# A change to a kernel

A Trainium2 kernel in raw Bass. Each change is traced through the code before it is run; then its result is given, and at the end why.

## The inputs

From the reference program:

~~~python
kernel_name = 'mk_vit_tower_d1_tok_img1024_r4_8afc2c'
~~~

The reference program's inputs, by name, type and shape:

~~~text
x: float32 [64, 3, 96, 96]
L0_tok_ln1_w: float32 [768]
L0_tok_ln1_b: float32 [768]
L0_tok_lin_w: float32 [768, 256]
L0_tok_lin_b: float32 [256]
L0_tok_ln2_w: float32 [256]
L0_tok_ln2_b: float32 [256]
L0_tok_pos_embedding: float32 [1, 37, 256]
L0_tok_cls_token: float32 [1, 1, 256]
L0_attn_Wq: float32 [256, 256]
L0_attn_bq: float32 [256]
L0_attn_Wk: float32 [256, 256]
L0_attn_bk: float32 [256]
L0_attn_Wv: float32 [256, 256]
L0_attn_bv: float32 [256]
L0_attn_Wo: float32 [256, 256]
L0_attn_bo: float32 [256]
L0_ffn_Wg: float32 [256, 1024]
L0_ffn_bg: float32 [1024]
L0_ffn_Wu: float32 [256, 1024]
L0_ffn_bu: float32 [1024]
L0_ffn_Wd: float32 [1024, 256]
L0_ffn_bd: float32 [256]
L0_ffn_Wq: float32 [256, 512]
L0_ffn_keys: float32 [4, 64, 2, 64]
L0_ffn_down_embed: float32 [1024, 256]
L0_ffn_up_embed: float32 [1024, 256]
~~~

## The kernel

This version passes the check below. Parts that the changes do not touch are left out, as marked.

~~~python
from contextlib import ExitStack
import concourse.bass as bass
from concourse import mybir
F32 = mybir.dt.float32
F32R = mybir.dt.float32r
BF16 = mybir.dt.bfloat16
ALU = mybir.AluOpType
ACT = mybir.ActivationFunctionType
AX = mybir.AxisListType.X
B, CH, IMG, P = 64, 3, 96, 16
NP_ = (IMG // P) ** 2
S = NP_ + 1
PD = P * P * CH
D = 256
H, DK = 16, 16
G = 3
R = G * S
C = R + 1
NA = -(-B // G)
KP = PD // 128
KD = D // 128
HC = H // KD
HB = H // 4
N = B * S
NB = -(-N // 128)
F = 1024
KF = F // 128
PH, NK, RET = 4, 64, 64
NE = 1024
XR = NE // NK
T8 = 8
EPS = 1e-5
BIG = 65536.0
def late(t, n):
    return not isinstance(t, int) or t >= n
def steps(engine, body, n, ahead, behind):
    first = -ahead
    lo = 4
    hi = n - ahead
    hi -= (hi - lo) % 2
    for t in range(first, lo):
        body(t // 2, t % 2, lambda k, t=t: 0 <= t + k < n)
    with engine.Fori(lo // 2, hi // 2) as j:
        for u in (0, 1):
            body(j, u, lambda k: True)
    for t in range(hi, n + behind):
        body(t // 2, t % 2, lambda k, t=t: 0 <= t + k < n)
def tile_at(j, u, k):
    q = u + k
    return 2 * j + q, j + q // 2, q % 2
def vit_tower(nc, I, out, h1_dram):
    with ExitStack() as ctx:
        def sb(name, shape, dt=F32):
            return ctx.enter_context(nc.sbuf_tensor(name, shape, dt))
        def sem(name):
            return ctx.enter_context(nc.semaphore(name))
# ... lines 57 to 113 left out
        pos_zero = sem("pos_zero")
        phase_a_ready = sem("phase_a_ready")
        h1_stored = [sem("h1_stored0"), sem("h1_stored1")]
        h_loaded = [sem("h_loaded0"), sem("h_loaded1")]
        simw_ps = sem("simw_ps")
        simw_ready = sem("simw_ready")
        stf = sb("stf", [128, 2, 6])
        mvf = sb("mvf", [128, 2, 2])
        vef = sb("vef", [128, 1])
        rstdf = sb("rstdf", [128, 2])
        hf = sb("hf", [128, D])
        hfT = sb("hfT", [128, KD, 128])
        hfT_hi = sb("hfT_hi", [128, KD, 128], F32R)
        hfT_lo = sb("hfT_lo", [128, KD, 128], F32R)
        sims = sb("sims", [128, 2, 2, PH, NK])
        def ps(name, shape):
            return ctx.enter_context(nc.psum_tensor(name, shape, F32))
        ps_x = ps("ps_x", [128, 512])
        ps_yl = ps("ps_yl", [128, 2, 512])
        ps_y = ps_yl[:, 0, :]
        ps_l = ps_yl[:, 1, :]
        ps_o = ps("ps_o", [128, 512])
        ps_s = ps("ps_s", [128, 4, 512])
        ps_m, ps_e, ps_out = ps_x, ps_yl, ps_o
        ps_g = ps_s[:, 0:2, :]
        ps_u = ps_s[:, 2:4, :]
        names = ("stf_ready mvf_ready vef_ready rstdf_ready hf_ready hxb_ready hfT_ps hfT_ready hi_ready lo_ready "
                 "sim_ps sims_ready e_ps e_tanh gate_ps up_ps gate_ready gate_t_ready up_ready "
                 "silu_ready top_ready grid_ready best_ready rel_ready negm_ready erel_ready z_ready "
                 "rz_ready pair_ready exp_ready epair_ready picked_ready act_ready hid_ready "
                 "coef_ready half_ready sum_ready coefT_ps wT_ready out_ps res_ready "
                 "const_ready neg_mean_ready shift_ready stored0 stored1").split()
        q = {n: sem("b_" + n) for n in names}
        def by_feature(pe, ps, w, ms):
            for m in ms:
                for k in range(KD):
                    i = pe.matmul(ps[:, m // 4, (m % 4) * 128:(m % 4 + 1) * 128],
                                  w[:, k, m * 128:(m + 1) * 128], hfT[:, k, :], start=k == 0, stop=k == KD - 1)
            return i
        def sim_products(pe):
            for k in range(KD):
                pe.matmul(ps_m[:, :], hfT_hi[:, k, :], simw_lo[:, k, :], start=k == 0, stop=False)
                pe.matmul(ps_m[:, :], hfT_hi[:, k, :], simw_hi[:, k, :], start=False, stop=False)
                i = pe.matmul(ps_m[:, :], hfT_lo[:, k, :], simw_hi[:, k, :], start=False, stop=k == KD - 1)
            return i
        with ExitStack() as ca:
            def sa(name, shape, dt=F32):
                return ca.enter_context(nc.sbuf_tensor(name, shape, dt))
            lin_f = sa("lin_f", [128, KP, D])
            lin_hi = sa("lin_hi", [128, KP, D], F32R)
            lin_lo = sa("lin_lo", [128, KP, D], F32R)
            xin = sa("xin", [C, 2, PD])
            xn = sa("xn", [C, 2, PD])
            st1 = sa("st1", [C, 2, 12])
            st2 = sa("st2", [C, 2, 6])
            st3 = sa("st3", [C, 2, 6])
            mv1 = sa("mv1", [C, 2, 2])
            mv2 = sa("mv2", [C, 2, 2])
            mv3 = sa("mv3", [C, 2, 2])
            ve = sa("ve", [C, 3, 1])
            rstd = sa("rstd", [C, 3, 2])
# ... lines 175 to 200 left out
            x_loaded = [ctx.enter_context(nc.semaphore(f"x_loaded{u}")) for u in (0, 1)]
# ... lines 202 to 207 left out
            ve_ready = [ctx.enter_context(nc.semaphore(f"ve_ready{k}")) for k in range(3)]
# ... lines 209 to 275 left out
                def load_x(t, j, u):
                    if late(t, 2):
                        sp.wait_ge(xn_ready, t - 1)
                    sp.dma_start(xin[:, u, :], I["x"][t, :, :]).then_inc(x_loaded[u], 16)
                def store(t, j, u):
                    sp.wait_ge(h1_ready, t + 1)
                    if isinstance(t, int) and t == NA - 1:
                        new = B - (NA - 1) * G
                        sp.dma_start(h1_dram[(B - new) * S:B * S, :],
                                     h1[R - new * S:R, u, :]).then_inc(h1_stored[u], 16)
                    else:
                        sp.dma_start(h1_dram[bass.ds(t * R, R), :], h1[0:R, u, :]).then_inc(h1_stored[u], 16)
                def body(j, u, has):
                    if has(4) and late(tile_at(j, u, 4)[0], 4):
                        load_x(*tile_at(j, u, 4))
                    if has(-1):
                        store(*tile_at(j, u, -1))
                    if has(1) and not has(2):
                        for v in (0, 1):
                            sp.wait_ge(h1_stored[v], 16 * (2 - v))
                        for v in (0, 1):
                            sp.dma_start(hx[:, v, :], h1_dram[v * 128:(v + 1) * 128, :]).then_inc(h_loaded[v], 16)
# ... lines 298 to 332 left out
                def make_rstd(k, t, var, dst):
                    pool.tensor_tensor(ve[:, k, :], var, eps[0:C, :], ALU.add).then_inc(ve_ready[k], 1)
                    pool.wait_ge(ve_ready[k], t + 1)
                    return pool.tensor_tensor(dst, ve[:, k, :], mhalf[0:C, :], ALU.pow)
# ... lines 337 to 384 left out
            def _(dve):
                dve.memset(v_aug[:, :, :, :], 1.0).then_inc(heads_ready, 1)
                def fold_gain():
                    dve.wait_ge(w_lin, n_loads_lin)
                    dve.tensor_tensor(lin_f[:, :, :], lin_w[:, :, :],
                                      ln1_w[:, :].unsqueeze(2).to_broadcast([128, KP, D]),
                                      ALU.mult).then_inc(fold_ready, 1)
                    dve.wait_ge(lin_hi_ready, 1)
                    dve.tensor_tensor(lin_lo[:, :, :], lin_f[:, :, :], lin_hi[:, :, :],
                                      ALU.subtract).then_inc(lin_lo_ready, 1)
                def bf16_masks():
                    dve.wait_ge(w_a, n_loads_a)
                    dve.tensor_copy(mask_b[:, :], mask_f[:, :]).then_inc(mask_ready, 1)
                def fold_bias():
                    bf16_masks()
                    dve.wait_ge(bias_ps, 1)
                    dve.tensor_tensor(lin_bias[:, :], ps_o[0:C, 0:D], lin_bias[:, :], ALU.add).then_inc(bias_ready, 1)
                    dve.wait_ge(bias_ready, 1)
                def positions():
                    dve.wait_ge(w_b, n_loads_rows)
                    dve.tensor_tensor(pos_add[:, :], pos_add[:, :], pos[:, :], ALU.add).then_inc(pos_ready, 1)
                    dve.wait_ge(pos_ready, 1)
                def head_masks():
                    dve.wait_ge(w_a, n_loads_a)
                    dve.tensor_copy(headmask_b[:, :, :],
                                    headmask[:, :].unsqueeze(2).to_broadcast([128, HC, C])).then_inc(heads_ready, 1)
                    dve.wait_ge(heads_ready, 2)
                def aggregate(ready, mv, st, done, t, u):
                    if isinstance(t, int):
                        dve.wait_ge(ready, t + 1)
                    dve.bn_aggr(mv[:, u, :], st[:, u, :]).then_inc(done, 1)
                def normaliser(t, j, u):
                    if not isinstance(t, int):
                        dve.wait_ge(st2_ready, t + 3)
                    dve.wait_ge(pv_ps, t + 1)
                    pv = ps_o[0:C, 0:H * (DK + 1)].rearrange("p (h d) -> p h d", h=H)
                    dve.reciprocal(rden[:, :], pv[:, :, DK]).then_inc(rden_ready, 1)
                def normalise(t, j, u):
                    dve.wait_ge(rden_ready, t + 1)
                    pv = ps_o[0:C, 0:H * (DK + 1)].rearrange("p (h d) -> p h d", h=H)
                    dve.tensor_tensor(o[:, :].rearrange("p (h d) -> p h d", h=H), pv[:, :, 0:DK],
                                      rden[:, :].unsqueeze(2).to_broadcast([C, H, DK]),
                                      ALU.mult).then_inc(o_ready, 1)
                def row_max(t, j, u):
                    for b in range(4):
                        dve.wait_ge(s_ps, 4 * t + b + 1)
                        dve.tensor_reduce(mx[:, b * HB:(b + 1) * HB],
                                          ps_s[0:C, b, 0:HB * C].rearrange("p (h k) -> p h k", h=HB),
                                          AX, ALU.max).then_inc(max_ready, 1)
                def residual(t, j, u):
                    dve.wait_ge(wo_ps, t + 1)
                    dve.wait_ge(hb_ready, t + 1)
                    if late(t, 2):
                        dve.wait_ge(h1_stored[u], 16 * j)
                    dve.tensor_tensor(h1[:, u, :], ps_o[0:C, 0:D], hb[:, u, :], ALU.add).then_inc(h1_ready, 1)
                def stats1(t, j, u):
                    dve.wait_ge(x_loaded[u], 16 * (j + 1))
                    dve.bn_stats(st1[:, u, 0:6], xin[:, u, 0:PD // 2])
                    dve.bn_stats(st1[:, u, 6:12], xin[:, u, PD // 2:PD]).then_inc(st1_ready, 1)
                def norm1_first():
                    dve.wait_ge(rstd1_ready, 1)
                    dve.tensor_scalar(xn[:, 0, :], xin[:, 0, :], mv1[:, 0, 0:1], rstd[:, 0, 0:1],
                                      ALU.subtract, ALU.mult).then_inc(xn_ready, 1)
                    fold_gain()
                def embed(t, j, u):
                    if not late(t, 1):
                        fold_bias()
                    dve.wait_ge(lin_ps, t + 1)
                    dve.tensor_tensor(y[:, :], ps_l[0:C, 0:D], lin_bias[:, :], ALU.add).then_inc(y_ready, 1)
                    dve.wait_ge(y_ready, t + 1)
                    dve.bn_stats(st2[:, u, :], y[:, :]).then_inc(st2_ready, 1)
                def split_xT(t, j, u, part):
                    ks, ps = ((slice(0, 4), ps_x), (slice(4, KP), ps_y))[part]
                    n = ks.stop - ks.start
                    dve.wait_ge(xT_hi_ready, t + 1)
                    if late(t, 1):
                        dve.wait_ge(lin_ps, t)
                    if part == 1 and not isinstance(t, int):
                        dve.wait_ge(st3_ready, t)
                    dve.tensor_tensor(xT_lo[:, ks, :], ps[:, 0:n * C].rearrange("p (k c) -> p k c", k=n),
                                      xT_hi[:, ks, :], ALU.subtract).then_inc(xT_ready, 1)
                def layer_norm2(t, j, u):
                    dve.wait_ge(rstd2_ready, t + 1)
                    dve.tensor_scalar(yn[:, :], y[:, :], mv2[:, u, 0:1], rstd[:, 1, u:u + 1],
                                      ALU.subtract, ALU.mult).then_inc(yn_ready, 1)
                def weigh(t, j, u):
                    if not late(t, 1):
                        positions()
                    dve.wait_ge(yn_ready, t + 1)
                    dve.tensor_tensor(yw[:, :], yn[:, :], ln2_w[:, :], ALU.mult).then_inc(yw_ready, 1)
                def tokens(t, j, u):
                    dve.wait_ge(yw_ready, t + 1)
                    dve.tensor_tensor(h[:, u, :], yw[:, :], pos_add[:, :], ALU.add).then_inc(h_ready, 1)
                    dve.wait_ge(h_ready, t + 1)
                    dve.bn_stats(st3[:, u, :], h[:, u, :]).then_inc(st3_ready, 1)
                def norm3(t, j, u):
                    dve.wait_ge(rstd3_ready, t + 1)
                    dve.tensor_scalar(hn[:, :], h[:, u, :], mv3[:, u, 0:1], rstd[:, 2, u:u + 1],
                                      ALU.subtract, ALU.mult).then_inc(hn_ready, 1)
                def copy_hnT(t, j, u):
                    dve.wait_ge(hnT_ps, t + 1)
                    dve.tensor_copy(hnT[:, :, :],
                                    ps_y[:, 0:KD * C].rearrange("p (k c) -> p k c", k=KD)).then_inc(hnT_ready, 1)
                def values(t, j, u):
                    if not late(t, 1):
                        head_masks()
                    dve.wait_ge(v_ps, t + 1)
                    if not isinstance(t, int):
                        dve.wait_ge(st1_ready, t + 3)
                    dve.tensor_tensor(v_aug[:, u, :, 0:DK],
                                      ps_o[0:C, 0:D].rearrange("p (h d) -> p h d", h=H),
                                      bv[:, :].rearrange("p (h d) -> p h d", h=H), ALU.add).then_inc(v_ready, 1)
                def expand_k(t, j, u):
                    dve.wait_ge(kb_ready, t + 1)
                    for c in range(KD):
                        i = dve.tensor_tensor(k_exp[:, c, :, :], kTb[:, c, :].unsqueeze(1).to_broadcast([128, HC, C]),
                                              headmask_b[:, :, :], ALU.mult)
                    i.then_inc(kexp_ready, 1)
                def expand_q(t, j, u):
                    dve.wait_ge(qk_ready, t + 1)
                    for c in range(KD):
                        i = dve.tensor_tensor(q_exp[:, c, :, :], qT[:, c, :].unsqueeze(1).to_broadcast([128, HC, C]),
                                              headmask[:, :].unsqueeze(2).to_broadcast([128, HC, C]), ALU.mult)
                    i.then_inc(qexp_ready, 1)
                def first_of_phase_b():
                    dve.wait_ge(h_loaded[0], 16)
                    dve.bn_stats(stf[:, 0, :], hx[:, 0, :]).then_inc(q["stf_ready"], 1)
                    dve.wait_ge(q["stf_ready"], 1)
                    dve.bn_aggr(mvf[:, 0, :], stf[:, 0, :]).then_inc(q["mvf_ready"], 1)
                    dve.wait_ge(q["rstdf_ready"], 1)
                    dve.tensor_scalar(hf[:, :], hx[:, 0, :], mvf[:, 0, 0:1], rstdf[:, 0:1],
                                      ALU.subtract, ALU.mult).then_inc(q["hf_ready"], 1)
                    dve.wait_ge(simw_hi_ready, 1)
                    dve.tensor_tensor(simw_lo[:, :, :], simw[:, :, :], simw_hi[:, :, :],
                                      ALU.subtract).then_inc(simw_ready, 1)
                    dve.wait_ge(q["hi_ready"], 1)
                    dve.wait_ge(q["hfT_ready"], 1)
                    dve.tensor_tensor(hfT_lo[:, :, :], hfT[:, :, :], hfT_hi[:, :, :],
                                      ALU.subtract).then_inc(q["lo_ready"], 1)
                    dve.wait_ge(h_loaded[1], 16)
                    dve.bn_stats(stf[:, 1, :], hx[:, 1, :]).then_inc(q["stf_ready"], 1)
                    dve.wait_ge(q["stf_ready"], 2)
                    dve.bn_aggr(mvf[:, 1, :], stf[:, 1, :]).then_inc(q["mvf_ready"], 1)
                    dve.wait_ge(q["rstdf_ready"], 2)
                    dve.wait_ge(q["hfT_ps"], 1)
                    dve.tensor_scalar(hf[:, :], hx[:, 1, :], mvf[:, 1, 0:1], rstdf[:, 1:2],
                                      ALU.subtract, ALU.mult).then_inc(q["hf_ready"], 1)
                def body(j, u, has):
                    t1, u1 = tile_at(j, u, 1)[::2]
                    t3, u3 = tile_at(j, u, 3)[::2]
                    if has(1):
                        embed(*tile_at(j, u, 1))
                    if has(-1):
                        normaliser(*tile_at(j, u, -1))
                    if has(1):
                        aggregate(st2_ready, mv2, st2, mv2_ready, t1, u1)
                    if has(-1):
                        normalise(*tile_at(j, u, -1))
                    if has(0):
                        row_max(*tile_at(j, u, 0))
                    if has(1):
                        layer_norm2(*tile_at(j, u, 1))
                    if has(2):
                        split_xT(*tile_at(j, u, 2), 0)
                    if has(1):
                        weigh(*tile_at(j, u, 1))
                        tokens(*tile_at(j, u, 1))
                    if has(2):
                        split_xT(*tile_at(j, u, 2), 1)
                    if has(1):
                        aggregate(st3_ready, mv3, st3, mv3_ready, t1, u1)
                    if has(-1):
                        residual(*tile_at(j, u, -1))
                    if has(0) and not has(1):
# ... lines 559 to 576 left out
            def _(act):
                def copy_xT(t, j, u):
                    act.wait_ge(xT_ps, t + 1)
                    if late(t, 1):
                        act.wait_ge(lin_ps, t)
                    act.activation(xT_hi[:, 0:4, :], ps_x[:, 0:4 * C].rearrange("p (k c) -> p k c", k=4), ACT.Copy)
                    act.activation(xT_hi[:, 4:KP, :], ps_y[:, 0:2 * C].rearrange("p (k c) -> p k c", k=2),
                                   ACT.Copy).then_inc(xT_hi_ready, 1)
                    if late(t, 1) and not late(t, 2):
                        act.wait_ge(simw_ps, 1)
                        act.activation(simw[:, :, :], ps_s[:, 0:KD, :], ACT.Copy)
                        act.activation(simw_hi[:, :, :], ps_s[:, 0:KD, :], ACT.Copy).then_inc(simw_hi_ready, 1)
                def norm1(t, j, u):
                    act.wait_ge(shift1_ready, t + 1)
                    if late(t, 2):
                        act.wait_ge(xT_ps, t - 1)
                    act.activation(xn[:, u, :], xin[:, u, :], ACT.Identity, bias=shift1[:, u:u + 1],
                                   scale=rstd[:, 0, u:u + 1]).then_inc(xn_ready, 1)
                def copy_oT(t, j, u):
                    act.wait_ge(oT_ps, t + 1)
                    act.activation(oT[:, :, :], ps_o[:, 0:KD * C].rearrange("p (k c) -> p k c", k=KD),
                                   ACT.Copy).then_inc(oT_ready, 1)
                def exp_scores(t, j, u):
                    for b in range(4):
                        act.wait_ge(st_ps, 4 * t + b + 1)
                        i = act.activation(pT[:, b * HB:(b + 1) * HB, :],
                                           ps_s[0:C, b, 0:HB * C].rearrange("p (h q) -> p h q", h=HB),
                                           ACT.Exp, scale=float(DK) ** -0.5)
                    i.then_inc(p_ready, 1)
# ... lines 606 to 653 left out
                act.activation(sims[:, 0, :, :, :].rearrange("p a b c -> p (a b c)"), ps_m[:, :],
                               ACT.Copy).then_inc(q["sims_ready"], 1)
            @block.tensor
            def _(pe):
                def bias_product():
                    pe.wait_ge(rep_ready, 1)
                    for k in range(KP):
                        i = pe.matmul(ps_o[0:C, 0:D], ln1_b_rep[:, k, :], lin_w[:, k, :],
                                      start=k == 0, stop=k == KP - 1)
                    i.then_inc(bias_ps, 1)
# ... lines 664 to 677 left out
                def transpose_o(t, j, u):
                    pe.wait_ge(o_ready, t + 1)
                    for k in range(KD):
                        i = pe.transpose(ps_o[:, k * C:(k + 1) * C], o[:, k * 128:(k + 1) * 128], ident[0:C, 0:C])
                    i.then_inc(oT_ps, 1)
# ... lines 683 to 696 left out
                def project_o(t, j, u):
                    pe.wait_ge(oT_ready, t + 1)
                    for k in range(KD):
                        i = pe.matmul(ps_o[0:C, 0:D], oT[:, k, :], wo[:, k, :], start=k == 0, stop=k == KD - 1)
                    i.then_inc(wo_ps, 1)
                def scores(t, j, u):
                    pe.wait_ge(qexp_ready, t + 1)
                    for b in range(4):
                        c, s0 = b // 2, (b % 2) * HB
                        pe.wait_ge(max_ready, 4 * t + b + 1)
                        pe.matmul(ps_s[0:C, b, 0:HB * C], kT[:, c, :], q_exp[:, c, s0:s0 + HB, :],
                                  start=True, stop=False)
                def transpose_hn(t, j, u, has_next):
                    if has_next:
                        pe.wait_ge(xT_ready, 2 * t + 4)
                    pe.wait_ge(hn_ready, t + 1)
                    for k in range(KD):
                        i = pe.transpose(ps_y[:, k * C:(k + 1) * C], hn[:, k * 128:(k + 1) * 128], ident[0:C, 0:C])
                    i.then_inc(hnT_ps, 1)
                def shift(t, j, u):
                    for b in range(4):
                        if b % 2 == 0:
                            pe.wait_ge(diag_ready, 2 * t + b // 2 + 1)
                        pe.matmul(ps_s[0:C, b, 0:HB * C], sum_lhs[:, :], diag[:, b * HB:(b + 1) * HB, :],
                                  start=False, stop=True).then_inc(st_ps, 1)
                def project_v(t, j, u):
                    pe.wait_ge(hnT_ready, t + 1)
                    if not late(t, 1):
                        pe.wait_ge(w_a, n_loads_a)
                        pe.wait_ge(bias_ready, 1)
                    if late(t, 2):
                        pe.wait_ge(h1_ready, t - 1)
                    for k in range(KD):
                        i = pe.matmul(ps_o[0:C, 0:D], hnT[:, k, :], wv[:, k, :], start=k == 0, stop=k == KD - 1)
                    i.then_inc(v_ps, 1)
                def project(w, ps, m, done):
                    for k in range(KD):
                        i = pe.matmul(ps[:, m * C:(m + 1) * C], w[:, k, m * 128:(m + 1) * 128], hnT[:, k, :],
                                      start=k == 0, stop=k == KD - 1)
                    if m == KD - 1:
                        i.then_inc(done, 1)
                def fold_similarities():
                    pe.wait_ge(w_sim, 32)
                    for k in range(KD):
                        for n in range(2 * PH):
                            i = pe.matmul(ps_s[:, k, n * NK:(n + 1) * NK], wqf[:, n, k * 128:(k + 1) * 128],
                                          keys[:, n, :], start=True, stop=True)
                    i.then_inc(simw_ps, 1)
                def transpose_first():
                    pe.wait_ge(q["hf_ready"], 1)
                    for k in range(KD):
                        i = pe.transpose(ps_m[:, k * 128:(k + 1) * 128], hf[:, k * 128:(k + 1) * 128], ident[:, :])
                    i.then_inc(q["hfT_ps"], 1)
                def linear(t, k):
                    if k == 0:
                        pe.wait_ge(xT_ready, 2 * t + 2)
                        if late(t, 1):
                            pe.wait_ge(y_ready, t)
                        else:
                            pe.wait_ge(lin_lo_ready, 1)
                    pe.matmul(ps_l[0:C, 0:D], xT_hi[:, k, :], lin_lo[:, k, :], start=k == 0, stop=False)
                    pe.matmul(ps_l[0:C, 0:D], xT_hi[:, k, :], lin_hi[:, k, :], start=False, stop=False)
                    i = pe.matmul(ps_l[0:C, 0:D], xT_lo[:, k, :], lin_hi[:, k, :], start=False, stop=k == KP - 1)
                    if k == KP - 1:
                        i.then_inc(lin_ps, 1)
# ... lines 762 to 815 left out
                def body_after(j, u, has):
                    last = tile_at(j, u, -1)
                    pe.wait_ge(q["hi_ready"], 1)
                    pe.wait_ge(q["lo_ready"], 1)
                    pe.wait_ge(simw_ready, 1)
                    sim_products(pe).then_inc(q["sim_ps"], 1)
                    transpose_o(*last)
                    by_feature(pe, ps_g, wg, range(KF)).then_inc(q["gate_ps"], 1)
                    project_o(*last)
                    by_feature(pe, ps_u, wu, range(KF)).then_inc(q["up_ps"], 1)
                steps(pe, body, NA, 3, 0)
                body_after(NA // 2, NA % 2, None)
        with ExitStack() as cb:
            def sbb(name, shape, dt=F32):
                return cb.enter_context(nc.sbuf_tensor(name, shape, dt))
            hxb = sbb("hxb", [128, 2, D])
            gate = sbb("gate", [128, 2, KF, 128])
            gate_t = sbb("gate_t", [128, 2, KF, 128])
            upp = sbb("upp", [128, 2, KF, 128])
            act_a = sbb("act_a", [128, KF, 128])
            hid = sbb("hid", [128, KF, 128])
            de_t = sbb("de_t", [128, NE // 128, 128])
            silu2 = sbb("silu2", [128, NE // 128, 128])
            top = sbb("top", [128, 2, PH, T8])
            grid = sbb("grid", [128, PH, T8, T8])
            best = sbb("best", [128, PH, T8])
            rel = sbb("rel", [128, PH, T8])
            erel = sbb("erel", [128, PH, T8])
            neg_m = sbb("neg_m", [128, PH])
            zsum = sbb("zsum", [128, PH])
            rz = sbb("rz", [128, PH])
            pair = sbb("pair", [128, PH, XR, NK])
            epair = sbb("epair", [128, PH, XR, NK])
            picked = sbb("picked", [128, PH])
            picked_sum = sbb("picked_sum", [128, 1])
            heads_one = sbb("heads_one", [128, 1])
            neg_mean = sbb("neg_mean", [128, 1])
            shift = sbb("shift", [128, 1])
            coef = sbb("coef", [128, 2, NE])
            wT = sbb("wT", [128, NE // 128, 128])
            res = sbb("res", [128, 2, D])
            stored = [q["stored0"], q["stored1"]]
            block = cb.enter_context(nc.Block())
            def rows_at(t):
                return N - 128 if isinstance(t, int) and t == NB - 1 else t * 128
            @block.sync
            def _(sp):
                def load_h(t, j, u):
                    if late(t, 2):
                        sp.wait_ge(q["hf_ready"], t - 1)
                        sp.wait_ge(q["hxb_ready"], t - 1)
                    sp.dma_start(hx[:, u, :], h1_dram[bass.ds(rows_at(t), 128), :]).then_inc(h_loaded[u], 16)
                def store(t, j, u):
                    sp.wait_ge(q["res_ready"], t + 1)
                    new = N - (NB - 1) * 128 if isinstance(t, int) and t == NB - 1 else 128
                    sp.dma_start(out[bass.ds(rows_at(t) + 128 - new, new), :],
                                 res[128 - new:128, u, :]).then_inc(stored[u], 16)
                def body(j, u, has):
                    if has(3) and late(tile_at(j, u, 3)[0], 2):
                        load_h(*tile_at(j, u, 3))
                    if has(-1):
                        store(*tile_at(j, u, -1))
# ... lines 878 to 881 left out
            def _(pool):
                pool.memset(heads_one[:, :], float(PH)).then_inc(q["const_ready"], 1)
                def body(j, u, has):
                    if has(1):
                        t, _, tu = tile_at(j, u, 1)
                        pool.wait_ge(h_loaded[tu], 16 * (tile_at(j, u, 1)[1] + 1))
                        if late(t, 2):
                            pool.wait_ge(q["res_ready"], t - 1)
                        pool.tensor_tensor(hxb[:, tu, :], hx[:, tu, :], bd[:, :], ALU.add).then_inc(q["hxb_ready"], 1)
                    if has(2) and late(tile_at(j, u, 2)[0], 2):
                        t, _, tu = tile_at(j, u, 2)
                        pool.wait_ge(q["mvf_ready"], t + 1)
                        pool.tensor_tensor(neg_mean[:, :], mvf[:, tu, 0:1], minus_one[:, :],
                                           ALU.mult).then_inc(q["neg_mean_ready"], 1)
                        pool.tensor_tensor(vef[:, :], mvf[:, tu, 1:2], eps[:, :], ALU.add).then_inc(q["vef_ready"], 1)
                        pool.wait_ge(q["vef_ready"], t + 1)
                        pool.tensor_tensor(rstdf[:, tu:tu + 1], vef[:, :], mhalf[:, :],
# ... lines 899 to 902 left out
                        pool.tensor_tensor(shift[:, :], neg_mean[:, :], rstdf[:, tu:tu + 1],
                                           ALU.mult).then_inc(q["shift_ready"], 1)
                steps(pool, body, NB, 2, 1)
            @block.vector
            def _(dve):
                dve.wait_ge(q["const_ready"], 1)
                def stats(t, j, u):
                    dve.wait_ge(h_loaded[u], 16 * (j + 1))
                    dve.bn_stats(stf[:, u, :], hx[:, u, :]).then_inc(q["stf_ready"], 1)
                def aggregate(t, j, u):
                    if isinstance(t, int):
                        dve.wait_ge(q["stf_ready"], t + 1)
                    dve.bn_aggr(mvf[:, u, :], stf[:, u, :]).then_inc(q["mvf_ready"], 1)
                def split_hfT(t, j, u):
                    dve.wait_ge(q["hi_ready"], t + 1)
                    if late(t, 1):
                        dve.wait_ge(q["sim_ps"], t)
                    dve.tensor_tensor(hfT_lo[:, :, :], hfT[:, :, :], hfT_hi[:, :, :],
                                      ALU.subtract).then_inc(q["lo_ready"], 1)
                def expert_silu(t, j, u):
                    if late(t, 1):
                        dve.wait_ge(q["wT_ready"], t)
                    dve.wait_ge(q["e_tanh"], t + 1)
                    dve.scalar_tensor_tensor(silu2[:, :, :].rearrange("p a b -> p (a b)"),
                                             de_t[:, :, :].rearrange("p a b -> p (a b)"), 1.0,
                                             ps_e[:, :, :].rearrange("p a b -> p (a b)"),
                                             ALU.add, ALU.mult).then_inc(q["silu_ready"], 1)
                def top_keys(t, j, u):
                    if isinstance(t, int):
                        dve.wait_ge(q["sims_ready"], t + 1)
                    for p in range(2):
                        for n in range(PH):
                            i = dve.max(top[:, p, n, :], sims[:, u, p, n, :])
                    i.then_inc(q["top_ready"], 1)
                def top_pairs(t, j, u):
                    dve.wait_ge(q["top_ready"], t + 1)
                    dve.tensor_tensor(grid[:, :, :, :],
                                      top[:, 0, :, :].unsqueeze(3).to_broadcast([128, PH, T8, T8]),
                                      top[:, 1, :, :].unsqueeze(2).to_broadcast([128, PH, T8, T8]),
                                      ALU.add).then_inc(q["grid_ready"], 1)
                def best_pairs(t, j, u):
                    for n in range(PH):
                        i = dve.max(best[:, n, :], grid[:, n, :, :].rearrange("p a b -> p (a b)"))
                    i.then_inc(q["best_ready"], 1)
                def relative(t, j, u):
                    dve.wait_ge(q["best_ready"], t + 1)
                    dve.tensor_scalar(neg_m[:, :], best[:, :, 0], -1.0, None, ALU.mult).then_inc(q["negm_ready"], 1)
                    dve.tensor_tensor(rel[:, :, :], best[:, :, :],
                                      best[:, :, 0:1].to_broadcast([128, PH, T8]),
                                      ALU.subtract).then_inc(q["rel_ready"], 1)
                def normaliser(t, j, u):
                    dve.wait_ge(q["erel_ready"], t + 1)
                    dve.tensor_reduce(zsum[:, :], erel[:, :, :], AX, ALU.add).then_inc(q["z_ready"], 1)
                    dve.wait_ge(q["z_ready"], t + 1)
                    dve.reciprocal(rz[:, :], zsum[:, :]).then_inc(q["rz_ready"], 1)
                def pair_sums(t, j, u, n):
                    if n == 0:
                        dve.wait_ge(q["grid_ready"], t + 1)
                    dve.tensor_tensor(pair[:, n, :, :],
                                      sims[:, u, 0, n, 0:XR].unsqueeze(2).to_broadcast([128, XR, NK]),
                                      sims[:, u, 1, n, :].unsqueeze(1).to_broadcast([128, XR, NK]),
                                      ALU.add).then_inc(q["pair_ready"], 1)
                def pick(t, j, u, n):
                    dve.wait_ge(q["epair_ready"], PH * t + n + 1)
                    dve.scalar_tensor_tensor(pair[:, n, :, :].rearrange("p a b -> p (a b)"),
                                             pair[:, n, :, :].rearrange("p a b -> p (a b)"), best[:, n, T8 - 1:T8],
                                             epair[:, n, :, :].rearrange("p a b -> p (a b)"),
                                             ALU.is_ge, ALU.mult, accum_out=picked[:, n:n + 1]).then_inc(q["picked_ready"], 1)
                def add_heads(t, j, u, n):
                    dve.wait_ge(q["picked_ready"], PH * t + n + 2)
                    if n and not isinstance(t, int):
                        dve.wait_ge(q["sims_ready"], t + 2)
                    a, b, done = (n, n + 1, q["half_ready"] if n else q["coef_ready"])
                    dve.tensor_tensor(coef[:, n // 2, :], pair[:, a, :, :].rearrange("p a b -> p (a b)"),
                                      pair[:, b, :, :].rearrange("p a b -> p (a b)"), ALU.add).then_inc(done, 1)
                def rest_of(t, j, u):
                    dve.wait_ge(q["picked_ready"], PH * t + PH)
                    dve.tensor_reduce(picked_sum[:, :], picked[:, :], AX, ALU.add).then_inc(q["sum_ready"], 1)
                def add_rest(t, j, u):
                    dve.wait_ge(q["half_ready"], t + 1)
                    dve.wait_ge(q["sum_ready"], t + 1)
                    dve.scalar_tensor_tensor(coef[:, 1, NE - 1:NE], coef[:, 1, NE - 1:NE], picked_sum[:, 0:1],
                                             heads_one[:, :], ALU.subtract, ALU.add).then_inc(q["coef_ready"], 1)
                def weights(t, j, u):
                    dve.wait_ge(q["coefT_ps"], t + 1)
                    dve.wait_ge(q["silu_ready"], t + 1)
                    if late(t, 1):
                        dve.wait_ge(q["out_ps"], t)
                    dve.scalar_tensor_tensor(wT[:, :, :].rearrange("p a b -> p (a b)"),
                                             silu2[:, :, :].rearrange("p a b -> p (a b)"), 0.5,
                                             ps_g[:, :, :].rearrange("p a b -> p (a b)"),
                                             ALU.mult, ALU.mult).then_inc(q["wT_ready"], 1)
                def mlp_a(t, j, u):
                    if not isinstance(t, int):
                        dve.wait_ge(q["stf_ready"], t + 3)
                    dve.wait_ge(q["gate_t_ready"], t + 1)
                    dve.scalar_tensor_tensor(act_a[:, :, :], gate_t[:, u, :, :], 1.0, gate[:, u, :, :],
                                             ALU.add, ALU.mult).then_inc(q["act_ready"], 1)
                def mlp_b(t, j, u):
                    dve.wait_ge(q["act_ready"], t + 1)
                    dve.wait_ge(q["up_ready"], t + 1)
                    if late(t, 1):
                        dve.wait_ge(q["out_ps"], t)
                    dve.scalar_tensor_tensor(hid[:, :, :], act_a[:, :, :], 0.5, upp[:, u, :, :],
                                             ALU.mult, ALU.mult).then_inc(q["hid_ready"], 1)
                def result(t, j, u):
                    dve.wait_ge(q["hxb_ready"], t + 1)
                    dve.wait_ge(q["out_ps"], t + 1)
                    if late(t, 2):
                        dve.wait_ge(stored[u], 16 * j)
                    dve.tensor_tensor(res[:, u, :], ps_out[:, 0:D], hxb[:, u, :], ALU.add).then_inc(q["res_ready"], 1)
                def body(j, u, has):
                    now, nxt, prv = tile_at(j, u, 0), tile_at(j, u, 1), tile_at(j, u, -1)
                    second = tile_at(j, u, 2)
                    norm_second = has(2) and late(second[0], 2)
                    if has(0):
                        top_keys(*now)
                    if has(-1):
                        weights(*prv)
                    if has(0):
                        top_pairs(*now)
                        pair_sums(*now, 0)
                        best_pairs(*now)
                        relative(*now)
                        pair_sums(*now, 1)
                    if has(1) and late(nxt[0], 1):
                        split_hfT(*nxt)
                    if has(0):
                        normaliser(*now)
                        expert_silu(*now)
                        pair_sums(*now, 2)
                        pair_sums(*now, 3)
                    if has(-1):
                        result(*prv)
                    if norm_second:
                        stats(*second)
                    if has(0):
                        mlp_a(*now)
                    if norm_second:
                        aggregate(*second)
                    if has(0):
                        pick(*now, 0)
                        mlp_b(*now)
                        pick(*now, 1)
                        pick(*now, 2)
                        add_heads(*now, 0)
# ... lines 1049 to 1054 left out
            def _(act):
                def copy_hfT(t, j, u):
                    act.wait_ge(q["hfT_ps"], t + 1)
                    act.activation(hfT[:, :, :], ps_m[:, 0:D].rearrange("p (k c) -> p k c", k=KD),
                                   ACT.Copy).then_inc(q["hfT_ready"], 1)
                    act.activation(hfT_hi[:, :, :], ps_m[:, 0:D].rearrange("p (k c) -> p k c", k=KD),
                                   ACT.Copy).then_inc(q["hi_ready"], 1)
                def norm(t, j, u):
                    act.wait_ge(q["shift_ready"], t - 1)
                    act.wait_ge(q["hfT_ps"], t)
                    act.activation(hf[:, :], hx[:, u, :], ACT.Identity, bias=shift[:, 0:1],
                                   scale=rstdf[:, u:u + 1]).then_inc(q["hf_ready"], 1)
                def copy_sims(t, j, u):
                    act.wait_ge(q["sim_ps"], t + 1)
                    act.activation(sims[:, u, :, :, :].rearrange("p a b c -> p (a b c)"), ps_m[:, :],
                                   ACT.Copy).then_inc(q["sims_ready"], 1)
                def gates(t, j, u):
                    act.wait_ge(q["gate_ps"], t + 1)
                    for m in range(KF):
                        i = act.activation(gate[:, u, m, :], ps_g[:, m // 4, (m % 4) * 128:(m % 4 + 1) * 128],
                                           ACT.Identity, bias=bg[:, m:m + 1])
                    i.then_inc(q["gate_ready"], 1)
                    act.wait_ge(q["gate_ready"], t + 1)
                    act.activation(gate_t[:, u, :, :], gate[:, u, :, :], ACT.Tanh, scale=0.5).then_inc(q["gate_t_ready"], 1)
                def ups(t, j, u):
                    act.wait_ge(q["up_ps"], t + 1)
                    for m in range(KF):
                        i = act.activation(upp[:, u, m, :], ps_u[:, m // 4, (m % 4) * 128:(m % 4 + 1) * 128],
                                           ACT.Identity, bias=bu[:, m:m + 1])
                    i.then_inc(q["up_ready"], 1)
                def expert_tanh(t, j, u):
                    act.wait_ge(q["e_ps"], t + 1)
                    if late(t, 1):
                        act.wait_ge(q["silu_ready"], t)
                    act.activation(de_t[:, :, :].rearrange("p a b -> p (a b)"),
                                   ps_e[:, :, :].rearrange("p a b -> p (a b)"), ACT.Tanh, scale=0.5).then_inc(q["e_tanh"], 1)
                def exp_best(t, j, u):
                    act.wait_ge(q["rel_ready"], t + 1)
                    act.activation(erel[:, :, :], rel[:, :, :], ACT.Exp).then_inc(q["erel_ready"], 1)
                def shares(t, j, u, n):
                    act.wait_ge(q["negm_ready"], t + 1)
                    act.wait_ge(q["pair_ready"], PH * t + n + 1)
                    act.activation(epair[:, n, :, :], pair[:, n, :, :], ACT.Exp,
                                   bias=neg_m[:, n:n + 1]).then_inc(q["exp_ready"], 1)
                    act.wait_ge(q["exp_ready"], PH * t + n + 1)
                    act.wait_ge(q["rz_ready"], t + 1)
                    act.activation(epair[:, n, :, :], epair[:, n, :, :], ACT.Copy,
                                   scale=rz[:, n:n + 1]).then_inc(q["epair_ready"], 1)
# ... lines 1103 to 1131 left out
            def _(pe):
                def transpose_h(t, j, u):
                    pe.wait_ge(q["hf_ready"], t + 1)
                    if late(t, 1):
                        pe.wait_ge(q["sims_ready"], t)
                    for k in range(KD):
                        i = pe.transpose(ps_m[:, k * 128:(k + 1) * 128], hf[:, k * 128:(k + 1) * 128], ident[:, :])
                    i.then_inc(q["hfT_ps"], 1)
                def similarities(t, j, u):
                    pe.wait_ge(q["hfT_ready"], t + 1)
                    pe.wait_ge(q["lo_ready"], t + 1)
                    sim_products(pe).then_inc(q["sim_ps"], 1)
                def experts(t, j, u):
                    pe.wait_ge(q["silu_ready"], t)
                    by_feature(pe, ps_e, down, range(KF)).then_inc(q["e_ps"], 1)
                def gate_up(t, j, u):
                    if late(t, 2):
                        pe.wait_ge(q["wT_ready"], t - 1)
                    else:
                        pe.wait_ge(q["gate_ready"], t)
                    by_feature(pe, ps_g, wg, range(KF)).then_inc(q["gate_ps"], 1)
                    pe.wait_ge(q["up_ready"], t)
                    by_feature(pe, ps_u, wu, range(KF)).then_inc(q["up_ps"], 1)
                def mlp_out(t, j, u):
                    pe.wait_ge(q["hid_ready"], t + 1)
                    if late(t, 1):
                        pe.wait_ge(q["res_ready"], t)
                    for m in range(KF):
                        pe.matmul(ps_out[:, 0:D], hid[:, m, :], wd[:, m, :], start=m == 0, stop=False)
                def transpose_coef(t, j, u, has_next):
                    if has_next:
                        pe.wait_ge(q["gate_ready"], t + 2)
                    for half in range(2):
                        pe.wait_ge(q["coef_ready"], 2 * t + half + 1)
                        for m in range(NE // 128):
                            i = pe.matmul(ps_g[:, m // 4, (m % 4) * 128:(m % 4 + 1) * 128],
                                          coef[:, half, m * 128:(m + 1) * 128], ident[:, :],
                                          start=half == 0 and m % 4 == 0, stop=half == 1 and m % 4 == 3,
                                          is_transpose=True)
                    i.then_inc(q["coefT_ps"], 1)
                def experts_out(t, j, u):
                    pe.wait_ge(q["wT_ready"], t + 1)
                    for m in range(NE // 128):
                        i = pe.matmul(ps_out[:, 0:D], wT[:, m, :], up[:, m, :], start=False, stop=m == NE // 128 - 1)
                    i.then_inc(q["out_ps"], 1)
# ... lines 1177 to 1194 left out
_WEIGHTS = None
def kernel(**inputs):
# ... lines 1197 to 1200 left out
    def rows(w):
        return np.ascontiguousarray(w.reshape(-1, 128, w.shape[1]).transpose(1, 0, 2))
    def cols(b):
        return np.ascontiguousarray(b.reshape(-1, 128).T)
# ... lines 1205 to 1217 left out
    mask = np.concatenate([
        np.concatenate([ones, image_q]), np.concatenate([ones, image]),
        np.tile(np.concatenate([far, near_k]), (1, HB)), np.tile(np.concatenate([far, near_q]), (1, HB)),
# ... lines 1221 to 1243 left out
    args = {k[3:]: nc.dram_tensor(k, v.shape, F32, kind="ExternalInput").ap() for k, v in feeds.items()}
    out = nc.dram_tensor("out", (N, D), F32, kind="ExternalOutput").ap()
    h1_dram = nc.dram_tensor("h1_dram", (N, D), F32, kind="Internal").ap()
# ... lines 1247 to 1250 left out
~~~

## The check

Each version is built for the chip and then run in the instruction-level simulator with its race detector on. The run must end, and the outputs must be finite and agree with the reference within bounds. A version can fail by a data race, a semaphore race, a deadlock, NaN or inf, wrong values, a read of memory that it has not written, or a refusal by the build. The simulator fills memory that was never written with NaN and refuses most reads of bytes that still belong to an earlier tile.

## Change 1, to the kernel above

~~~diff
--- before.py
+++ after.py
@@ -126,6 +126,11 @@
         hfT_hi = sb("hfT_hi", [128, KD, 128], F32R)
         hfT_lo = sb("hfT_lo", [128, KD, 128], F32R)
         sims = sb("sims", [128, 2, 2, PH, NK])
+        top = sb("top", [128, 2, PH, T8])
+        grid = sb("grid", [128, PH, T8, T8])
+        best = sb("best", [128, PH, T8])
+        rel = sb("rel", [128, PH, T8])
+        neg_m = sb("neg_m", [128, PH])
         def ps(name, shape):
             return ctx.enter_context(nc.psum_tensor(name, shape, F32))
         ps_x = ps("ps_x", [128, 512])
@@ -156,6 +161,29 @@
                 pe.matmul(ps_m[:, :], hfT_hi[:, k, :], simw_hi[:, k, :], start=False, stop=False)
                 i = pe.matmul(ps_m[:, :], hfT_lo[:, k, :], simw_hi[:, k, :], start=False, stop=k == KD - 1)
             return i
+        def top_keys(dve, t, j, u):
+            if isinstance(t, int):
+                dve.wait_ge(q["sims_ready"], t + 1)
+            for p in range(2):
+                for n in range(PH):
+                    i = dve.max(top[:, p, n, :], sims[:, u, p, n, :])
+            i.then_inc(q["top_ready"], 1)
+        def top_pairs(dve, t, j, u):
+            dve.wait_ge(q["top_ready"], t + 1)
+            dve.tensor_tensor(grid[:, :, :, :],
+                              top[:, 0, :, :].unsqueeze(3).to_broadcast([128, PH, T8, T8]),
+                              top[:, 1, :, :].unsqueeze(2).to_broadcast([128, PH, T8, T8]),
+                              ALU.add).then_inc(q["grid_ready"], 1)
+        def best_pairs(dve, t, j, u):
+            for n in range(PH):
+                i = dve.max(best[:, n, :], grid[:, n, :, :].rearrange("p a b -> p (a b)"))
+            i.then_inc(q["best_ready"], 1)
+        def relative(dve, t, j, u):
+            dve.wait_ge(q["best_ready"], t + 1)
+            dve.tensor_scalar(neg_m[:, :], best[:, :, 0], -1.0, None, ALU.mult).then_inc(q["negm_ready"], 1)
+            dve.tensor_tensor(rel[:, :, :], best[:, :, :],
+                              best[:, :, 0:1].to_broadcast([128, PH, T8]),
+                              ALU.subtract).then_inc(q["rel_ready"], 1)
         with ExitStack() as ca:
             def sa(name, shape, dt=F32):
                 return ca.enter_context(nc.sbuf_tensor(name, shape, dt))
@@ -506,6 +534,12 @@
                         i = dve.tensor_tensor(q_exp[:, c, :, :], qT[:, c, :].unsqueeze(1).to_broadcast([128, HC, C]),
                                               headmask[:, :].unsqueeze(2).to_broadcast([128, HC, C]), ALU.mult)
                     i.then_inc(qexp_ready, 1)
+                def best_of_phase_b():
+                    top_keys(dve, 0, 0, 0)
+                    top_pairs(dve, 0, 0, 0)
+                    dve.wait_ge(q["grid_ready"], 1)
+                    best_pairs(dve, 0, 0, 0)
+                    relative(dve, 0, 0, 0)
                 def first_of_phase_b():
                     dve.wait_ge(h_loaded[0], 16)
                     dve.bn_stats(stf[:, 0, :], hx[:, 0, :]).then_inc(q["stf_ready"], 1)
@@ -540,6 +574,8 @@
                         aggregate(st2_ready, mv2, st2, mv2_ready, t1, u1)
                     if has(-1):
                         normalise(*tile_at(j, u, -1))
+                    if has(-1) and not has(0):
+                        best_of_phase_b()
                     if has(0):
                         row_max(*tile_at(j, u, 0))
                     if has(1):
@@ -836,12 +872,7 @@
             hid = sbb("hid", [128, KF, 128])
             de_t = sbb("de_t", [128, NE // 128, 128])
             silu2 = sbb("silu2", [128, NE // 128, 128])
-            top = sbb("top", [128, 2, PH, T8])
-            grid = sbb("grid", [128, PH, T8, T8])
-            best = sbb("best", [128, PH, T8])
-            rel = sbb("rel", [128, PH, T8])
             erel = sbb("erel", [128, PH, T8])
-            neg_m = sbb("neg_m", [128, PH])
             zsum = sbb("zsum", [128, PH])
             rz = sbb("rz", [128, PH])
             pair = sbb("pair", [128, PH, XR, NK])
@@ -927,29 +958,6 @@
                                              de_t[:, :, :].rearrange("p a b -> p (a b)"), 1.0,
                                              ps_e[:, :, :].rearrange("p a b -> p (a b)"),
                                              ALU.add, ALU.mult).then_inc(q["silu_ready"], 1)
-                def top_keys(t, j, u):
-                    if isinstance(t, int):
-                        dve.wait_ge(q["sims_ready"], t + 1)
-                    for p in range(2):
-                        for n in range(PH):
-                            i = dve.max(top[:, p, n, :], sims[:, u, p, n, :])
-                    i.then_inc(q["top_ready"], 1)
-                def top_pairs(t, j, u):
-                    dve.wait_ge(q["top_ready"], t + 1)
-                    dve.tensor_tensor(grid[:, :, :, :],
-                                      top[:, 0, :, :].unsqueeze(3).to_broadcast([128, PH, T8, T8]),
-                                      top[:, 1, :, :].unsqueeze(2).to_broadcast([128, PH, T8, T8]),
-                                      ALU.add).then_inc(q["grid_ready"], 1)
-                def best_pairs(t, j, u):
-                    for n in range(PH):
-                        i = dve.max(best[:, n, :], grid[:, n, :, :].rearrange("p a b -> p (a b)"))
-                    i.then_inc(q["best_ready"], 1)
-                def relative(t, j, u):
-                    dve.wait_ge(q["best_ready"], t + 1)
-                    dve.tensor_scalar(neg_m[:, :], best[:, :, 0], -1.0, None, ALU.mult).then_inc(q["negm_ready"], 1)
-                    dve.tensor_tensor(rel[:, :, :], best[:, :, :],
-                                      best[:, :, 0:1].to_broadcast([128, PH, T8]),
-                                      ALU.subtract).then_inc(q["rel_ready"], 1)
                 def normaliser(t, j, u):
                     dve.wait_ge(q["erel_ready"], t + 1)
                     dve.tensor_reduce(zsum[:, :], erel[:, :, :], AX, ALU.add).then_inc(q["z_ready"], 1)
@@ -1015,15 +1023,18 @@
                     now, nxt, prv = tile_at(j, u, 0), tile_at(j, u, 1), tile_at(j, u, -1)
                     second = tile_at(j, u, 2)
                     norm_second = has(2) and late(second[0], 2)
-                    if has(0):
-                        top_keys(*now)
+                    best_due = has(0) and late(now[0], 1)
+                    if best_due:
+                        top_keys(dve, *now)
                     if has(-1):
                         weights(*prv)
+                    if best_due:
+                        top_pairs(dve, *now)
+                        pair_sums(*now, 0)
+                    if best_due:
+                        best_pairs(dve, *now)
+                        relative(dve, *now)
                     if has(0):
-                        top_pairs(*now)
-                        pair_sums(*now, 0)
-                        best_pairs(*now)
-                        relative(*now)
                         pair_sums(*now, 1)
                     if has(1) and late(nxt[0], 1):
                         split_hfT(*nxt)
~~~

### Trace

1. The hunks in order.
 - Persistent allocation: `top`, `grid`, `best`, `rel`, `neg_m` move from `sbb` (the `cb` stack) to `sb`.
 - `top_keys`, `top_pairs`, `best_pairs`, `relative` become outer helpers taking `dve`. They use `sims_ready`, `top_ready`, `grid_ready`, `best_ready`, `negm_ready`, `rel_ready`.
 - New `best_of_phase_b` in the first block's vector program calls them for tile 0, with an added wait on `grid_ready` at 1.
 - The first block's vector `body` calls it under `has(-1) and not has(0)`.
 - The five `sbb` allocations and the four local definitions go.
 - The second block's vector `body` gains `best_due = has(0) and late(now[0], 1)`, which now guards the four helpers and also `pair_sums(*now, 0)`. `pair_sums(*now, 1)` stays under `has(0)`.

2. Space. Per partition, `top` is 2*4*8*4 = 256 bytes, `grid` 4*8*8*4 = 1024, `best` 128, `rel` 128, `neg_m` 16: 1552 bytes in all. The second block's total is unchanged; the first block grows by 1552. Its total cannot be formed, as allocations are left out. No name is left unbound: the outer definitions precede both blocks, and `q` is defined before them.

3. Is the early call placed so that it can finish? `has(-1) and not has(0)` holds at t = NA, where NA = 22, once. `normalise` of tile 21 is issued just before it, so `o_ready` will reach 22. `top_keys(dve, 0, 0, 0)` waits `sims_ready` >= 1. That comes from the scalar engine's `act.activation(sims[:, 0, ...], ps_m[:, :], ...)`, which follows `sim_ps`. The tensor engine's `body_after` issues `sim_products` before `transpose_o(*last)`, needing only `hi_ready`, `lo_ready` and `simw_ready`. `lo_ready` and `simw_ready` come from `first_of_phase_b`; its call site is left out (after `if has(0) and not has(1):`), which suggests t = 21 but is not printed. If the scalar engine does its `copy_oT` first, that needs only `o_ready`, already issued. `residual`, which follows the new call, is not needed by any printed step on the way to `sims_ready`. No cycle shows.

4. Data order inside the new call. `top_keys` ends with one increment of `top_ready`, on the last of eight `dve.max`. `top_pairs` waits `top_ready` >= 1 and reads `top`. The added `dve.wait_ge(q["grid_ready"], 1)` stands before `best_pairs` reads `grid`. That wait matters: the Trainium skill's VectorE page says a same-engine read after write is not made safe by the drain. `relative` waits `best_ready` >= 1. Every read here has its wait. Operands are float32 SBUF tiles on the same engine as before, so they stay legal.

5. In the steady second-block path for t >= 1, is `grid` still ordered before `best_pairs`? `top_pairs` gives `grid_ready` = t + 1, `pair_sums(*now, 0)` waits it through `if n == 0: dve.wait_ge(q["grid_ready"], t + 1)`, and `best_pairs` follows. With tile 0's increments made in the first block, `top_ready`, `grid_ready`, `best_ready`, `negm_ready` and `rel_ready` all stand at 1 when tile 1 starts. Those counts agree.

6. Tile 0 in the second block. N = 64 * 37 = 2368 and NB = 19. At t = 0, `now[0]` is the integer 0, and `late(0, 1)` is `not isinstance(0, int) or 0 >= 1`, which is False. So `best_due` is False and both guarded groups are skipped. The first group holds `pair_sums(*now, 0)`, and `best_of_phase_b` does not call `pair_sums`. Who then writes `pair[:, 0, :, :]` for tile 0? The printed writers of `pair` are `pair_sums(n)` and `pick(n)`, and `pick(*now, 0)` itself reads the same bytes. `pair` remains an `sbb` tensor, allocated only in the second block, so no write in the first block can have been made under this name.

7. Which instruction reads it first? In the scalar program, `shares(0, ., ., 0)` waits `negm_ready` >= 1, already met, and `pair_ready` >= PH*0 + 0 + 1 = 1. The vector stream at t = 0 issues `pair_sums(*now, 1)`, which increments `pair_ready` to 1 after writing only `pair[:, 1]`. The wait meant for head 0 is thus met by head 1's increment. Then `act.activation(epair[:, 0, :, :], pair[:, 0, :, :], ACT.Exp, bias=neg_m[:, 0:1])` reads 16 * 64 * 4 = 4096 bytes per partition that nothing has written as `pair`. The `cb` stack opens after `ca` closes, so these bytes are either untouched or left from a first-block tensor. Either way it is a read of unwritten or foreign data.

8. Could something stop the machine before that read? `normaliser(0)` waits `erel_ready` >= 1, from `exp_best(0)`, which waits `rel_ready` >= 1, already given by the first block. `expert_silu(0)` waits `e_tanh` >= 1, from the experts' product, independent of `pair`. `pair_sums` 2 and 3 raise `pair_ready` to 2 and 3. The place of the `shares` calls in the scalar body is left out, but heads 0, 1 and 2 need counts 1, 2 and 3, which are all reached.

9. What follows the bad read? The counter is one short: after tile 0's sums it stands at 3. `shares(0, 3)` waits `pair_ready` >= 4. The next increment is tile 1's `pair_sums(*now, 0)`, behind the vector engine's tile 0 work. `add_heads(0, 0)` needs `picked_ready` >= 2, reachable. `rest_of(0)` needs `picked_ready` >= PH = 4, hence `epair_ready` >= 4, hence `shares(0, 3)`. With `rest_of` in tile 0's part (those lines are partly left out), the scalar engine waits on the vector engine and the reverse: a hang as well. It lies after `shares(0, 0)`, whose result `pick(0, 0)` must consume through `epair_ready` >= 1 before the vector engine can reach that point.

10. Weighing. The first-block addition looks sound. The fault is the guard that takes in `pair_sums(*now, 0)`, so head 0's sums are never computed for tile 0. This is certain on every schedule. It is met first as the scalar engine's read of `pair[:, 0]`, without a write under that name; the deadlock on `pair_ready` at 4 comes later. The forecast is a read of unwritten or foreign memory, with a hang as the alternative if the read were let through.

Verdict before the run: it reads memory that it has not written, or goes out of bounds (chance of passing: 2 in 100).

### Result

The version read memory that it had not written, or went out of bounds.

~~~text
RuntimeError: Attempt to read data for sbuf tensor pair (id: 109) accessed memory that's potentially conflicting with
  - hb (line 189, 
~~~

## Trying a fix

Steps 6 and 7 found this fault. The message names `pair` (id 109) as the tensor read, and its conflicting entry `hb`, line 189, fits step 7's bytes left from a first-block tensor; the rest is cut. The repair must run `pair_sums(*now, 0)` under `has(0)` for tile 0.

~~~diff
--- before.py
+++ after.py
@@ -1031,4 +1031,5 @@
                     if best_due:
                         top_pairs(dve, *now)
+                    if has(0):
                         pair_sums(*now, 0)
                     if best_due:
~~~

Tile 0 now writes `pair[:, 0]` first and raises `pair_ready` to 1, so heads 0 to 3 again match counts 1 to 4. Its wait on `grid_ready` at 1 is already met, and later tiles keep their order. The remaining risks are the early call's place against the left-out scalar order, a wait that `best_pairs` for tile 0 once supplied indirectly, and the first block's 1552 extra bytes; the build has evidently accepted that space. Chance of passing: 85 in 100.

The patched version passed the check.

The run confirms that computing tile 0's head 0 sums under `has(0)` is enough under the simulator; the patched version was not run on a chip. The patch cures the fault and adds no wait that the kernel before the change did not have. It gives up nothing of the change: the four moved steps still run for tile 0 in the first block. Another place to mend is `best_of_phase_b`, but only if `pair` moved to `sb` and `pair_sums` became an outer helper as well.

## Why change 1 failed

The deciding rule is the stated check: most reads of bytes that nothing has written or that still belong to an earlier tile are refused. A semaphore count does not say which bytes were written, so a wait for at least a count is met by whichever increment comes first.

Before the change, `pair_sums(*now, 0)` stood under `if has(0):` ahead of `pair_sums(*now, 1)`, so each tile gave its increments of `pair_ready` in head order, four per tile. The message does not name the reading instruction; `shares(0, ., ., 0)` is the likely one.

A chip would be harmed too, by the code alone: head 0 of tile 0 would use stale bytes, and `pair_ready` would be one short (not run).

The trace in hindsight. The forecast was right. Step 6 decided it, with step 7 for the count met by the wrong head.

Step 6 says "both guarded groups are skipped. The first group holds `pair_sums(*now, 0)`"; there are three `if best_due:` groups, and the second holds it. Step 3 says `copy_oT` "needs only `o_ready`"; it waits `oT_ps`, which `transpose_o` raises after `sim_products`.

The hang of step 9 was not reached, and it rests on the left-out place of `rest_of`. The patched version does not have its cause: `pair_ready` gains four per tile again. Step 3's call site of `first_of_phase_b` is left out. The passing run shows the early call of tile 0's top keys finishing under the simulator.

To carry over. When part of a tile's work moves to an earlier phase and its old place gets a guard, check each call under the guard for one that was not moved, and recount the semaphore it raised: a later increment can satisfy the wait meant for the missing write.
